# Relational graph layer with edge attention, then weighted neighbour layer, both normalized

A Trainium2 kernel in raw Bass, and a series of changes to it. Each change is traced through the code, then its result is given.

Edges are cut into chunks of 128, four chunks to a group, and the node tables are first built in DRAM. For each group GpSimd gathers source and destination rows, Tensor looks up relation coefficients and repeats them into `rep_ps`, Vector multiplies them by the turned source rows into `z`, and Tensor contracts `z` with the bases into messages. Scalar evaluates the attention and copies PSUM results out, Vector spreads weighted messages, and Tensor scatters them into `acc` while Scalar records the counts after each chunk. The groups overlap in slots: slot t expands group t, forms messages of group t - 1 and scatters group t - 2, with two SBUF buffers per stage and counted semaphores as the only order between engines. The last edge per node, a layer norm, and a second gather and scatter pass weighted by edge, normalized again, then give the output.

## The inputs

The reference program's inputs, by name, type and shape:

~~~text
x: float32 [3125, 32]
src: int32 [53125]
dst: int32 [53125]
edge_type_86: int32 [53125]
edge_weight: float32 [53125]
L0_gnn_weight: float32 [16, 32, 32]
L0_gnn_w_comp: float32 [86, 16]
L0_gnn_self_loop_weight: float32 [32, 32]
L0_gnn_A1_w: float32 [32, 32]
L0_gnn_A1_b: float32 [32]
L0_gnn_A2_w: float32 [32, 32]
L0_gnn_A2_b: float32 [32]
L0_gnn_rel_emb: float32 [86, 32]
~~~

## The kernel

This version passes the check below.

~~~python
from contextlib import ExitStack
import numpy as np
import concourse.bass as bass
import concourse.mybir as mybir
from concourse.alu_op_type import AluOpType as ALU
F32 = mybir.dt.float32
BF16 = mybir.dt.bfloat16
I32 = mybir.dt.int32
U32 = mybir.dt.uint32
ACT = mybir.ActivationFunctionType
AX = mybir.AxisListType.X
P = 128
D = 32
NB = 16
EPS = 1e-5
SLOTS = 25
HALF = 13
HS = 2 * HALF
GC = 4
KT = NB * D // P
BPT = P // D
KEY = 4096
RECIP, SHIFT = 5243, 17
VW = HALF * D
MW = VW + HALF
LW = D + 1
SRCW = P + D
TABW = 3 * D
def graph_kernel(nc, x, src, dst, etype, weight, bases, w_comp, self_w, a1_w, a1_b, a2_w, a2_b, rel_emb, out):
    N, E, R = x.shape[0], src.shape[0], w_comp.shape[0]
    ROWS = N // SLOTS
    PAD = N
    assert N == ROWS * SLOTS and ROWS < P and MW == HALF * LW
    CH = -(-E // (P * GC)) * GC
    GROUPS = CH // GC
    NBLK = 4
    BR = CH // NBLK
    FULL = E // P
    TAIL = E - FULL * P
    LASTROWS = FULL - (NBLK - 1) * BR
    assert CH == BR * NBLK and LASTROWS == BR - 1 and GROUPS % 2 == 0
    NT = -(-SLOTS // 4)
    SQ = 5
    QS = SLOTS // SQ
    src_tab = nc.dram_tensor("src_tab", [P * SLOTS, SRCW], F32).ap()
    dst_tab = nc.dram_tensor("dst_tab", [P * SLOTS, D], F32).ap()
    self_tab = nc.dram_tensor("self_tab", [P * SLOTS, D], F32).ap()
    x1_tab = nc.dram_tensor("x1_tab", [P * SLOTS, LW], F32).ap()
    chunk_tab = nc.dram_tensor("chunk_tab", [CH, 2 * P], F32).ap()
    type_tab = nc.dram_tensor("type_tab", [CH, P], BF16).ap()
    ctx = ExitStack()
    with ctx:
        def sb(name, shape, dt=F32):
            return ctx.enter_context(nc.sbuf_tensor(name, shape, dt))
        def sem(name):
            return ctx.enter_context(nc.semaphore(name))
        def need(eng, s, n):
            if not (isinstance(n, int) and n <= 0):
                eng.wait_ge(s, n)
        ident_i = sb("ident_i", [P, P], I32)
        ident = sb("ident", [P, P])
        iota_k = sb("iota_k", [P, 2 * P])
        iota_lo = sb("iota_lo", [P, HALF])
        type_id = sb("type_id", [P, 1])
        rep_i = sb("rep_i", [3 * NB, NB, D], I32)
        rep = sb("rep", [3 * NB, KT * P], BF16)
        node_id = sb("node_id", [P, SLOTS])
        pos_key = sb("pos_key", [P, P])
        eps_t = sb("eps_t", [P, 1])
        zeros = sb("zeros", [P, P], BF16)
        zrow = sb("zrow", [P, 512], BF16)
        x_sb = sb("x_sb", [P, SLOTS, D])
        src_n = sb("src_n", [BR, NBLK, P], I32)
        dst_n = sb("dst_n", [BR, NBLK, P], I32)
        typ_n = sb("typ_n", [BR, NBLK, P], I32)
        wgt_n = sb("wgt_n", [BR, NBLK, P])
        src_nf = sb("src_nf", [BR, NBLK, P])
        chunk_n = sb("chunk_n", [BR, NBLK, 2 * P])
        typ_nb = sb("typ_nb", [BR, NBLK, P], BF16)
        idx_all = sb("idx_all", [P, 2, CH], U32)
        scratch = sb("scratch", [P, 4, 2 * CH])
        n_f, row_f, slot_f, half_f = (scratch[:, i, :].rearrange("p (a c) -> p a c", a=2) for i in range(4))
        keyed = scratch[:, :, :].rearrange("p i c -> p (i c)")[:, 0:SLOTS * P].rearrange("p (s e) -> p s e", s=SLOTS)
        q_i = sb("q_i", [P, 2, CH], I32)
        k_all = sb("k_all", [P, 2, CH])
        lo_all = sb("lo_all", [P, 2, CH])
        w_all = sb("w_all", [P, CH])
        small_raw = sb("small_raw", [R, 3 * NB])
        small_res = sb("small_res", [R, 2, 3 * NB])
        small_bf = sb("small_bf", [R, 3, 3 * NB], BF16)
        rel_p = sb("rel_p", [R, 3, D], BF16)
        comp_p = sb("comp_p", [R, 3, NB], BF16)
        base_w = sb("base_w", [P, KT, D])
        a_raw = sb("a_raw", [P, 2, D])
        prod_w = sb("prod_w", [P, 4, TABW])
        bias_t = sb("bias_t", [P, 2, D])
        xT = sb("xT", [P, NT, P])
        dst_rows = sb("dst_rows", [P, SLOTS, D])
        self_rows = sb("self_rows", [P, SLOTS, D])
        stage = [sb(f"stage{i}", [P, 2, GC], U32) for i in range(2)]
        types_b = [sb(f"types_b{i}", [R, GC * P], BF16) for i in range(2)]
        type_hot = [sb(f"type_hot{i}", [R, GC * P], BF16) for i in range(2)]
        gx = [sb(f"gx{i}", [P, GC, SRCW]) for i in range(2)]
        gy = [sb(f"gy{i}", [P, GC, D]) for i in range(2)]
        compT = [sb(f"compT{i}", [3 * NB, GC * P], BF16) for i in range(2)]
        xsT = [sb(f"xsT{i}", [P, GC * P]) for i in range(2)]
        z_rows = sb("z_rows", [P, SLOTS * 2 * P])
        z = [z_rows[:, i * KT * GC * P:(i + 1) * KT * GC * P].rearrange("p (k e) -> p k e", k=KT) for i in range(2)]
        rows = z_rows[:, :].rearrange("p (s e) -> p s e", s=SLOTS)
        msgT = [sb(f"msgT{i}", [P, P]) for i in range(2)]
        yr = [sb(f"yr{i}", [P, GC, D]) for i in range(2)]
        prod = [sb(f"prod{i}", [P, GC, D]) for i in range(2)]
        score = [sb(f"score{i}", [P, GC]) for i in range(2)]
        score_r = [sb(f"score_r{i}", [P, GC]) for i in range(2)]
        att = [sb(f"att{i}", [P, GC]) for i in range(2)]
        att_lo = [sb(f"att_lo{i}", [P, GC, HALF]) for i in range(2)]
        row_hot = [sb(f"row_hot{i}", [P, GC, 2 * P]) for i in range(2)]
        spread = [sb(f"spread{i}", [P, GC, MW]) for i in range(2)]
        counts = sb("counts", [P, CH * HS])
        src_rows = counts[:, 0:SLOTS * SRCW].rearrange("p (s c) -> p s c", c=SRCW)
        before = sb("before", [P, 2, CH])
        last_f = sb("last_f", [P, SLOTS])
        last_chunk = sb("last_chunk", [P, SLOTS], U32)
        key_f = sb("key_f", [P, SLOTS])
        key_u = sb("key_u", [P, SLOTS], U32)
        last_src = sb("last_src", [P, SLOTS], U32)
        curr = sb("curr", [P, SLOTS, D])
        has_in = sb("has_in", [P, SLOTS])
        h0 = sb("h0", [P, SLOTS, D])
        h1 = sb("h1", [P, SLOTS, D])
        mean = sb("mean", [P, SLOTS])
        cen = sb("cen", [P, SLOTS, D])
        sq = sb("sq", [P, SLOTS, D])
        var = sb("var", [P, SLOTS])
        std = sb("std", [P, SLOTS])
        rstd = sb("rstd", [P, SLOTS])
        x1 = sb("x1", [P, SLOTS, LW])
        y_out = sb("y_out", [P, SLOTS, D])
        dst_stage = [sb(f"dst_stage{i}", [P, GC], U32) for i in range(2)]
        g1 = [sb(f"g1{i}", [P, GC, LW]) for i in range(2)]
        slot_hot = [sb(f"slot_hot{i}", [P, GC, HALF]) for i in range(2)]
        acc = ctx.enter_context(nc.psum_tensor("acc", [P, 2, 512], F32))
        rep_ps = ctx.enter_context(nc.psum_tensor("rep_ps", [P, 2, 512], F32))
        comp_ps = ctx.enter_context(nc.psum_tensor("comp_ps", [P, 512], F32))
        xs_ps = ctx.enter_context(nc.psum_tensor("xs_ps", [P, 512], F32))
        msgT_ps = ctx.enter_context(nc.psum_tensor("msgT_ps", [P, P], F32))
        rel_msg_ps = ctx.enter_context(nc.psum_tensor("rel_msg_ps", [P, 4, GC, D], F32))
        rel_ps, msg_ps = rel_msg_ps[:, 0:2, :, :], rel_msg_ps[:, 2:4, :, :]
        pool_const = sem("pool_const")
        dve_const = sem("dve_const")
        pads_set = sem("pads_set")
        idx_loaded = sem("idx_loaded")
        wgt_loaded = sem("wgt_loaded")
        x_loaded = sem("x_loaded")
        par_loaded = sem("par_loaded")
        small_loaded = sem("small_loaded")
        base_loaded = sem("base_loaded")
        types_stored = sem("types_stored")
        chunk_stored = sem("chunk_stored")
        src_stored = sem("src_stored")
        dst_stored = sem("dst_stored")
        self_stored = sem("self_stored")
        nat_ready = sem("nat_ready")
        typ_ready = sem("typ_ready")
        prep_pe = sem("prep_pe")
        xT_copied = sem("xT_copied")
        tab_ready = sem("tab_ready")
        idx_ready = sem("idx_ready")
        dve = sem("dve")
        parts_ready = sem("parts_ready")
        weights_ready = sem("weights_ready")
        types_loaded = [sem(f"types_loaded{i}") for i in range(2)]
        type_hot_ready = sem("type_hot_ready")
        staged = sem("staged")
        turns = sem("turns")
        gathered = [sem(f"gathered{i}") for i in range(2)]
        comp_ready = sem("comp_ready")
        comp_copied = sem("comp_copied")
        xs_ready = sem("xs_ready")
        xs_copied = sem("xs_copied")
        rel_ready = sem("rel_ready")
        rep_ready = sem("rep_ready")
        z_ready = sem("z_ready")
        msgT_ready = sem("msgT_ready")
        msgT_copied = sem("msgT_copied")
        msg_ready = sem("msg_ready")
        yr_ready = sem("yr_ready")
        prod_ready = sem("prod_ready")
        score_ready = sem("score_ready")
        relu_ready = sem("relu_ready")
        att_ready = sem("att_ready")
        lo_ready = sem("lo_ready")
        att_lo_ready = sem("att_lo_ready")
        hot_ready = sem("hot_ready")
        spread_ready = sem("spread_ready")
        scattered = sem("scattered")
        counted = sem("counted")
        last_ready = sem("last_ready")
        rows_in = [sem(f"rows_in{i}") for i in range(QS)]
        last_src_ready = sem("last_src_ready")
        curr_in = sem("curr_in")
        acc_read = sem("acc_read")
        acc_cleared = sem("acc_cleared")
        var_ready = sem("var_ready")
        std_ready = sem("std_ready")
        x1_ready = sem("x1_ready")
        x1_stored = sem("x1_stored")
        staged1 = sem("staged1")
        gathered1 = [sem(f"gathered1{i}") for i in range(2)]
        slot_ready1 = sem("slot_ready1")
        hot_ready1 = sem("hot_ready1")
        spread_ready1 = sem("spread_ready1")
        scattered1 = sem("scattered1")
        out_ready = sem("out_ready")
        out_stored = sem("out_stored")
        block = ctx.enter_context(nc.Block())
        def pairs(eng, first, last, step):
            with eng.Fori(first // 2, last // 2) as i:
                for b in range(2):
                    step(2 * i + b, b)
        def slots(eng, slot):
            slot(0, 0, 0, mid=False, old=False)
            slot(1, 1, 0, old=False)
            slot(2, 0, 1)
            slot(3, 1, 1)
            with eng.Fori(2, GROUPS // 2 - 1) as i:
                for b in range(2):
                    slot(2 * i + b, b, i)
            slot(GROUPS - 2, 0, GROUPS // 2 - 1)
            slot(GROUPS - 1, 1, GROUPS // 2 - 1, ahead=False)
            slot(GROUPS, 0, GROUPS // 2, new=False, ahead=False)
            slot(GROUPS + 1, 1, GROUPS // 2, new=False, mid=False, ahead=False)
        @block.sync
        def _(sp):
            nblk = "(b r) e -> r b e"
            def load_edges(tile, ap, s):
                full = ap[0:(NBLK - 1) * BR * P].rearrange("(b r e) -> r b e", r=BR, e=P)
                sp.dma_start(tile[:, 0:NBLK - 1, :], full).then_inc(s, 16)
                rest = ap[(NBLK - 1) * BR * P:FULL * P].rearrange("(r e) -> r e", e=P)
                sp.dma_start(tile[0:LASTROWS, NBLK - 1, :], rest).then_inc(s, 16)
                sp.dma_start(tile[LASTROWS:BR, NBLK - 1, 0:TAIL],
                             ap[FULL * P:E].rearrange("(r e) -> r e", r=1)).then_inc(s, 16)
            sp.wait_ge(pads_set, 6)
            sp.dma_start(x_sb[0:ROWS, :, :], x.rearrange("(r s) f -> r s f", s=SLOTS)).then_inc(x_loaded, 16)
            load_edges(src_n, src, idx_loaded)
            load_edges(dst_n, dst, idx_loaded)
            load_edges(typ_n, etype, idx_loaded)
            load_edges(wgt_n, weight, wgt_loaded)
            for q in range(4):
                rs = slice(q * D, (q + 1) * D)
                sp.dma_start(a_raw[rs, 0, :], a1_w).then_inc(par_loaded, 16)
                sp.dma_start(a_raw[rs, 1, :], a2_w).then_inc(par_loaded, 16)
                sp.dma_start(prod_w[rs, q, 2 * D:3 * D], self_w).then_inc(par_loaded, 16)
            sp.dma_start(bias_t[:, 0, :], a1_b.rearrange("(r f) -> r f", r=1).to_broadcast([P, D])).then_inc(par_loaded, 16)
            sp.dma_start(bias_t[:, 1, :], a2_b.rearrange("(r f) -> r f", r=1).to_broadcast([P, D])).then_inc(par_loaded, 16)
            sp.dma_start(small_raw[:, 0:D], rel_emb).then_inc(small_loaded, 16)
            sp.dma_start(small_raw[:, D:D + NB], w_comp).then_inc(small_loaded, 16)
            sp.dma_start(base_w[:, :, :], bases.rearrange("b i o -> (b i) o").rearrange("(k m) o -> m k o", k=KT)
                         ).then_inc(base_loaded, 16)
            sp.wait_ge(typ_ready, 1)
            sp.dma_start(type_tab.rearrange(nblk, b=NBLK), typ_nb[:, :, :]).then_inc(types_stored, 16)
            sp.wait_ge(tab_ready, BPT + 3 * NT)
            for tab, tile, s in ((src_tab, src_rows, src_stored), (dst_tab, dst_rows, dst_stored),
                                 (self_tab, self_rows, self_stored)):
                sp.dma_start(tab.rearrange("(r s) f -> r (s f)", s=SLOTS),
                             tile[:, :, :].rearrange("p s f -> p (s f)")).then_inc(s, 16)
            sp.wait_ge(nat_ready, 2)
            sp.dma_start(chunk_tab.rearrange(nblk, b=NBLK), chunk_n[:, :, :]).then_inc(chunk_stored, 16)
            sp.wait_ge(types_stored, 16)
            def load_types(t, b):
                need(sp, type_hot_ready, t - 1)
                sp.dma_start(types_b[b][:, :],
                             type_tab[bass.ds(t * GC, GC), :].rearrange("(a c) e -> a (c e)", a=1).to_broadcast([R, GC * P])
                             ).then_inc(types_loaded[b], 16)
            load_types(0, 0)
            load_types(1, 1)
            pairs(sp, 2, GROUPS, load_types)
            sp.wait_ge(x1_ready, 1)
            sp.dma_start(x1_tab.rearrange("(r s) f -> r (s f)", s=SLOTS),
                         x1[:, :, :].rearrange("p s f -> p (s f)")).then_inc(x1_stored, 16)
            sp.wait_ge(out_ready, 1)
            sp.dma_start(out.rearrange("(r s) f -> r (s f)", s=SLOTS),
                         y_out[0:ROWS, :, :].rearrange("p s f -> p (s f)")).then_inc(out_stored, 16)
            for s in (types_stored, chunk_stored, src_stored, dst_stored, self_stored, x1_stored, out_stored):
                sp.wait_ge(s, 16)
        @block.gpsimd
        def _(pool):
            g = nc.gpsimd
            small = dict(allow_small_or_imprecise_dtypes=True)
            g.iota(ident_i[:, :], [[1, P]], base=0, channel_multiplier=-1).then_inc(pool_const, 1)
            g.iota(rep_i[:, :, :], [[1, NB], [0, D]], base=0, channel_multiplier=-1).then_inc(pool_const, 1)
            g.iota(iota_k[:, :], [[1, 2 * P]], base=0, channel_multiplier=0, **small).then_inc(pool_const, 1)
            g.iota(iota_lo[:, :], [[1, HALF]], base=0, channel_multiplier=0, **small).then_inc(pool_const, 1)
            g.iota(type_id[:, :], [[0, 1]], base=0, channel_multiplier=1, **small).then_inc(pool_const, 1)
            g.iota(node_id[:, :], [[1, SLOTS]], base=0, channel_multiplier=SLOTS, **small).then_inc(pool_const, 1)
            g.iota(pos_key[:, :], [[KEY, P]], base=0, channel_multiplier=0, **small).then_inc(pool_const, 1)
            pool.wait_ge(src_stored, 16)
            pool.wait_ge(dst_stored, 16)
            pool.wait_ge(idx_ready, 1)
            def gather_group(t, b, done):
                need(pool, gathered[b], done)
                g.tensor_copy(stage[b][:, :, :], idx_all[:, :, bass.ds(t * GC, GC)]).then_inc(staged, 1)
                need(pool, prod_ready, t - 1)
                need(pool, xs_ready, t - 1)
                pool.wait_ge(staged, t + 1)
                pool.sem_inc(turns, 1)
                for j in range(GC):
                    g.indirect_dma_start(gx[b][:, j, :], None, src_tab,
                                         bass.IndirectOffsetOnAxis(stage[b][:, 0, j:j + 1], 0)).then_inc(gathered[b], 16)
                    g.indirect_dma_start(gy[b][:, j, :], None, dst_tab,
                                         bass.IndirectOffsetOnAxis(stage[b][:, 1, j:j + 1], 0)).then_inc(gathered[b], 16)
            gather_group(0, 0, 0)
            gather_group(1, 1, 0)
            with pool.Fori(1, GROUPS // 2) as i:
                for b in range(2):
                    gather_group(2 * i + b, b, i * (32 * GC))
            pool.wait_ge(chunk_stored, 16)
            pool.wait_ge(self_stored, 16)
            pool.wait_ge(last_ready, 1)
            for s in range(SLOTS):
                g.indirect_dma_start(rows[:, s, :], None, chunk_tab,
                                     bass.IndirectOffsetOnAxis(last_chunk[:, s:s + 1], 0)).then_inc(rows_in[s // SQ], 16)
            for s in range(SLOTS):
                if s % SQ == 0:
                    pool.wait_ge(last_src_ready, s // SQ + 1)
                g.indirect_dma_start(curr[:, s, :], None, self_tab,
                                     bass.IndirectOffsetOnAxis(last_src[:, s:s + 1], 0)).then_inc(curr_in, 16)
            pool.wait_ge(x1_stored, 16)
            def gather_group1(t, b, done):
                need(pool, gathered1[b], done)
                g.tensor_copy(dst_stage[b][:, :], idx_all[:, 1, bass.ds(t * GC, GC)]).then_inc(staged1, 1)
                need(pool, spread_ready1, (t - 1) * GC)
                pool.wait_ge(staged1, t + 1)
                pool.sem_inc(turns, 1)
                for j in range(GC):
                    g.indirect_dma_start(g1[b][:, j, :], None, x1_tab,
                                         bass.IndirectOffsetOnAxis(dst_stage[b][:, j:j + 1], 0)).then_inc(gathered1[b], 16)
            gather_group1(0, 0, 0)
            gather_group1(1, 1, 0)
            with pool.Fori(1, GROUPS // 2) as i:
                for b in range(2):
                    gather_group1(2 * i + b, b, i * (16 * GC))
        @block.tensor
        def _(pe):
            te = nc.tensor
            pe.wait_ge(dve_const, 1)
            pe.wait_ge(nat_ready, 2)
            pe.wait_ge(wgt_loaded, 48)
            for ps, tile in ((acc[:, 0, :], src_nf[:, :, :]), (acc[:, 1, :], chunk_n[:, :, 0:P]),
                             (comp_ps[:, :], wgt_n[:, :, :])):
                for b in range(NBLK):
                    m = te.transpose(ps[:, b * BR:(b + 1) * BR], tile[:, b, :], ident[0:BR, 0:BR])
                m.then_inc(prep_pe, 1)
            pe.wait_ge(x_loaded, 16)
            pe.wait_ge(weights_ready, 1)
            for j in range(NT):
                ns = min(4, SLOTS - 4 * j)
                if j >= 2:
                    pe.wait_ge(xT_copied, j - 1)
                te.transpose(xs_ps[0:ns * D, (j % 2) * P:(j % 2) * P + P],
                             x_sb[:, 4 * j:4 * j + ns, :].rearrange("p s f -> p (s f)"), ident[:, :]
                             ).then_inc(prep_pe, 1)
                pe.wait_ge(xT_copied, j + 1)
                if j >= 2:
                    pe.wait_ge(tab_ready, BPT + 3 * (j - 1))
                te.matmul(rep_ps[:, j % 2, 0:ns * TABW], xT[0:ns * D, j, :],
                          prod_w[0:ns * D, 0:ns, :].rearrange("p s c -> p (s c)"),
                          start=True, stop=True).then_inc(prep_pe, 1)
            pe.wait_ge(idx_ready, 1)
            for h in range(2):
                m = te.matmul(acc[:, h, 0:MW], zeros[:, :], zrow[:, 0:MW], start=True, stop=True)
            m.then_inc(acc_cleared, 1)
            pe.wait_ge(tab_ready, BPT + 3 * NT)
            pe.wait_ge(parts_ready, 1)
            pe.wait_ge(base_loaded, 16)
            def look_up_comp(t, b):
                pe.wait_ge(type_hot_ready, t + 1)
                need(pe, comp_copied, t)
                te.matmul(comp_ps[0:3 * NB, :], comp_p[:, :, :].rearrange("r a c -> r (a c)"), type_hot[b][:, :],
                          start=True, stop=True).then_inc(comp_ready, 1)
            def turn_x(t, b, chunks, got):
                if chunks[0] == 0:
                    need(pe, xs_copied, t)
                    pe.wait_ge(gathered[b], got)
                for j in chunks:
                    m = te.transpose(xs_ps[:, j * P:(j + 1) * P], gx[b][:, j, 0:P], ident[:, :])
                if chunks[-1] == GC - 1:
                    m.then_inc(xs_ready, 1)
            def look_up_rel(t, b):
                need(pe, yr_ready, t)
                for j in range(GC):
                    for a in range(3):
                        m = te.matmul(rel_ps[:, b, j, :], type_hot[b][:, j * P:(j + 1) * P], rel_p[:, a, :],
                                      start=(a == 0), stop=(a == 2))
                m.then_inc(rel_ready, 1)
            def repeat_comp(t, b, k):
                if k == 0:
                    pe.wait_ge(comp_copied, t + 1)
                need(pe, z_ready, t * KT + k - 1)
                te.matmul(rep_ps[:, k % 2, :], rep[:, k * P:(k + 1) * P], compT[b][:, :],
                          start=True, stop=True).then_inc(rep_ready, 1)
            def scatter(t, b, j):
                if j == 0:
                    pe.wait_ge(hot_ready, t + 1)
                pe.wait_ge(spread_ready, t * GC + j + 1)
                need(pe, counted, t * GC + j)
                for h in range(2):
                    m = te.matmul(acc[:, h, 0:MW], row_hot[b][:, j, h * P:(h + 1) * P], spread[b][:, j, :],
                                  start=False, stop=True, skip_group_check=True)
                m.then_inc(scattered, 1)
            def messages(t, b, k):
                if k == 0:
                    pe.wait_ge(z_ready, (t + 1) * KT)
                    need(pe, msgT_copied, t)
                for j in range(GC):
                    m = te.matmul(msgT_ps[j * D:(j + 1) * D, :], base_w[:, k, :], z[b][:, k, j * P:(j + 1) * P],
                                  start=(k == 0), stop=(k == KT - 1))
                if k == KT - 1:
                    m.then_inc(msgT_ready, 1)
            def turn_messages(t, b):
                pe.wait_ge(msgT_copied, t + 1)
                te.transpose(msg_ps[:, b, :, :].rearrange("p c f -> p (c f)"), msgT[b][:, :], ident[:, :]
                             ).then_inc(msg_ready, 1)
            def slot(t, b, half, new=True, mid=True, old=True, ahead=True):
                got = (half + 1 if b == 0 else half + 2) * (32 * GC)
                for j in range(GC):
                    if new:
                        repeat_comp(t, b, j)
                    if mid:
                        messages(t - 1, 1 - b, j)
                    if ahead and j == 1:
                        look_up_comp(t + 1, 1 - b)
                    if ahead and j >= 2:
                        turn_x(t + 1, 1 - b, (0, 1) if j == 2 else (2, 3), got)
                    if old:
                        scatter(t - 2, b, j)
                if ahead:
                    look_up_rel(t + 1, 1 - b)
                if mid:
                    turn_messages(t - 1, 1 - b)
            look_up_comp(0, 0)
            turn_x(0, 0, range(GC), 32 * GC)
            look_up_rel(0, 0)
            slots(pe, slot)
            pe.wait_ge(acc_read, 1)
            pe.wait_ge(counted, CH)
            for h in range(2):
                m = te.matmul(acc[:, h, 0:MW], zeros[:, :], zrow[:, 0:MW], start=True, stop=True)
            m.then_inc(acc_cleared, 1)
            def scatter1(t, b):
                pe.wait_ge(hot_ready1, t + 1)
                for j in range(GC):
                    pe.wait_ge(spread_ready1, t * GC + (j + 1))
                    for h in range(2):
                        m = te.matmul(acc[:, h, 0:MW], row_hot[b][:, j, h * P:(h + 1) * P], spread[b][:, j, :],
                                      start=False, stop=True, skip_group_check=True)
                    m.then_inc(scattered1, 1)
            with pe.Fori(0, GROUPS // 2) as i:
                for b in range(2):
                    scatter1(2 * i + b, b)
        @block.scalar
        def _(act):
            sc = nc.scalar
            def copy_comp(t, b):
                act.wait_ge(comp_ready, t + 1)
                need(act, rep_ready, (t - 1) * KT)
                sc.activation(compT[b][:, :], comp_ps[0:3 * NB, :], ACT.Copy).then_inc(comp_copied, 1)
            def copy_xs(t, b):
                act.wait_ge(xs_ready, t + 1)
                need(act, z_ready, (t - 1) * KT)
                sc.activation(xsT[b][:, :], xs_ps[:, :], ACT.Copy).then_inc(xs_copied, 1)
            def count(t, j):
                c = t * GC + j
                act.wait_ge(scattered, c + 1)
                sc.activation(counts[:, bass.ds(c * HS, HS)].rearrange("p (h l) -> p h l", h=2),
                              acc[:, :, VW:MW], ACT.Copy).then_inc(counted, 1)
            def attention(t, b):
                act.wait_ge(score_ready, t + 1)
                sc.activation(score_r[b][:, :], score[b][:, :], ACT.Relu, scale=float(D) ** -0.5).then_inc(relu_ready, 1)
                act.wait_ge(relu_ready, t + 1)
                need(act, att_lo_ready, t - 1)
                sc.activation(att[b][:, :], score_r[b][:, :], ACT.Tanh).then_inc(att_ready, 1)
            def slot(t, b, half, new=True, mid=True, old=True, ahead=True):
                if old:
                    count(t - 2, 0)
                    count(t - 2, 1)
                if new:
                    attention(t, b)
                if ahead:
                    copy_comp(t + 1, 1 - b)
                if old:
                    count(t - 2, 2)
                if mid:
                    act.wait_ge(msgT_ready, t)
                    need(act, msg_ready, t - 2)
                    sc.activation(msgT[1 - b][:, :], msgT_ps[:, :], ACT.Copy).then_inc(msgT_copied, 1)
                if ahead:
                    copy_xs(t + 1, 1 - b)
                if old:
                    count(t - 2, 3)
            copy_comp(0, 0)
            copy_xs(0, 0)
            slots(act, slot)
            for n in range(2):
                act.wait_ge(var_ready, n + 1)
                sc.activation(std[:, :], var[:, :], ACT.Sqrt, bias=eps_t[:, 0:1], scale=1.0 / D).then_inc(std_ready, 1)
        @block.vector
        def _(ve):
            v = nc.vector
            done = [0]
            def link(ins):
                done[0] += 1
                ins.then_inc(dve, 1)
                ve.wait_ge(dve, done[0])
            def slots_b(ap, n=D):
                return ap.unsqueeze(2).to_broadcast([P, ap.shape[1], n])
            v.memset(src_n[:, NBLK - 1, :], PAD).then_inc(pads_set, 1)
            v.memset(dst_n[:, NBLK - 1, :], PAD).then_inc(pads_set, 1)
            v.memset(typ_n[:, NBLK - 1, :], 0).then_inc(pads_set, 1)
            v.memset(wgt_n[:, NBLK - 1, :], 0.0).then_inc(pads_set, 1)
            v.memset(x_sb[96:P, :, :], 0.0).then_inc(pads_set, 1)
            v.memset(zeros[:, :], 0.0)
            v.memset(zrow[:, :], 0.0)
            v.memset(eps_t[:, :], EPS)
            v.memset(x1[:, :, D:LW], 1.0)
            v.memset(prod_w[:, :, :], 0.0).then_inc(pads_set, 1)
            ve.wait_ge(pool_const, 7)
            v.tensor_scalar(ident[:, :], ident_i[:, :], 0.0, None, ALU.is_equal).then_inc(dve_const, 1)
            link(v.tensor_scalar(rep_i[:, :, :], rep_i[:, :, :], NB - 1, None, ALU.bitwise_and))
            link(v.tensor_scalar(rep[:, :], rep_i[:, :, :].rearrange("p b f -> p (b f)"), 0.0, None, ALU.is_equal))
            ve.wait_ge(idx_loaded, 3 * 48)
            v.tensor_copy(typ_nb[:, :, :], typ_n[:, :, :]).then_inc(typ_ready, 1)
            v.tensor_copy(chunk_n[:, :, 0:P], dst_n[:, :, :]).then_inc(nat_ready, 1)
            link(v.tensor_copy(src_nf[:, :, :], src_n[:, :, :]))
            v.tensor_tensor(chunk_n[:, :, P:2 * P], src_nf[:, :, :],
                            pos_key[0:BR, :].unsqueeze(1).to_broadcast([BR, NBLK, P]), ALU.add).then_inc(nat_ready, 1)
            ve.wait_ge(par_loaded, 14 * 16)
            for q in range(4):
                rs = slice(q * D, (q + 1) * D)
                v.transpose(prod_w[rs, q, 0:D], a_raw[rs, 0, :])
                m = v.transpose(prod_w[rs, q, D:2 * D], a_raw[rs, 1, :])
            m.then_inc(weights_ready, 1)
            ve.wait_ge(x_loaded, 16)
            for r in range(BPT):
                v.tensor_copy(src_rows[:, :, r * D:(r + 1) * D], x_sb[:, :, :]).then_inc(tab_ready, 1)
            for j in range(NT):
                ns = min(4, SLOTS - 4 * j)
                s = slice(4 * j, 4 * j + ns)
                ve.wait_ge(prep_pe, 4 + 2 * j)
                v.tensor_copy(xT[0:ns * D, j, :], xs_ps[0:ns * D, (j % 2) * P:(j % 2) * P + P]).then_inc(xT_copied, 1)
                ve.wait_ge(prep_pe, 5 + 2 * j)
                got = rep_ps[:, j % 2, 0:ns * TABW].rearrange("p (s c) -> p s c", c=TABW)
                bias = [bias_t[:, a, :].unsqueeze(1).to_broadcast([P, ns, D]) for a in range(2)]
                v.tensor_tensor(src_rows[:, s, P:SRCW], got[:, :, 0:D], bias[0], ALU.add).then_inc(tab_ready, 1)
                v.tensor_tensor(dst_rows[:, s, :], got[:, :, D:2 * D], bias[1], ALU.add).then_inc(tab_ready, 1)
                v.tensor_copy(self_rows[:, s, :], got[:, :, 2 * D:3 * D]).then_inc(tab_ready, 1)
            ve.wait_ge(prep_pe, 3)
            for a in range(2):
                v.tensor_copy(idx_all[:, a, :], acc[:, a, 0:CH])
                link(v.tensor_copy(n_f[:, a, :], acc[:, a, 0:CH]))
            v.tensor_copy(w_all[:, :], comp_ps[:, 0:CH])
            link(v.tensor_scalar(q_i[:, :, :], n_f[:, :, :], float(RECIP), None, ALU.mult))
            link(v.tensor_scalar(q_i[:, :, :], q_i[:, :, :], SHIFT, None, ALU.logical_shift_right))
            link(v.tensor_copy(row_f[:, :, :], q_i[:, :, :]))
            link(v.scalar_tensor_tensor(slot_f[:, :, :], row_f[:, :, :], -float(SLOTS), n_f[:, :, :], ALU.mult, ALU.add))
            link(v.tensor_scalar(half_f[:, :, :], slot_f[:, :, :], float(HALF), None, ALU.is_ge))
            link(v.scalar_tensor_tensor(k_all[:, :, :], half_f[:, :, :], float(P), row_f[:, :, :], ALU.mult, ALU.add))
            link(v.scalar_tensor_tensor(lo_all[:, :, :], half_f[:, :, :], -float(HALF), slot_f[:, :, :],
                                        ALU.mult, ALU.add))
            v.memset(has_in[:, :], 0.0).then_inc(idx_ready, 1)
            ve.wait_ge(small_loaded, 32)
            link(v.tensor_copy(small_bf[:, 0, :], small_raw[:, :]))
            link(v.tensor_tensor(small_res[:, 0, :], small_raw[:, :], small_bf[:, 0, :], ALU.subtract))
            link(v.tensor_copy(small_bf[:, 1, :], small_res[:, 0, :]))
            link(v.tensor_tensor(small_res[:, 1, :], small_res[:, 0, :], small_bf[:, 1, :], ALU.subtract))
            link(v.tensor_copy(small_bf[:, 2, :], small_res[:, 1, :]))
            v.tensor_copy(rel_p[:, :, :], small_bf[:, :, 0:D])
            link(v.tensor_copy(comp_p[:, :, :], small_bf[:, :, D:D + NB]))
            v.memset(last_f[:, :], 0.0).then_inc(parts_ready, 1)
            def type_one_hot(t, b, got):
                ve.wait_ge(types_loaded[b], got)
                need(ve, rel_ready, t - 1)
                v.tensor_scalar(type_hot[b][:, :], types_b[b][:, :], type_id[0:R, 0:1], None,
                                ALU.is_equal).then_inc(type_hot_ready, 1)
            def times_x(t, b, k):
                ve.wait_ge(rep_ready, t * KT + (k + 1))
                if k == 0:
                    ve.wait_ge(xs_copied, t + 1)
                    need(ve, msgT_ready, t - 1)
                v.tensor_tensor(z[b][:, k, :], rep_ps[:, k % 2, :], xsT[b][:, :], ALU.mult).then_inc(z_ready, 1)
            def one_hots(t, b, a, hot, lo, hot_sem, lo_sem):
                c = bass.ds(t * GC, GC)
                v.tensor_tensor(lo, iota_lo[:, :].unsqueeze(1).to_broadcast([P, GC, HALF]),
                                lo_all[:, a, c].unsqueeze(2).to_broadcast([P, GC, HALF]),
                                ALU.is_equal).then_inc(lo_sem, 1)
                v.tensor_tensor(hot, iota_k[:, :].unsqueeze(1).to_broadcast([P, GC, 2 * P]),
                                k_all[:, a, c].unsqueeze(2).to_broadcast([P, GC, 2 * P]),
                                ALU.is_equal).then_inc(hot_sem, 1)
            def spread_msg(t, b, j):
                if j == 0:
                    ve.wait_ge(msg_ready, t + 1)
                    ve.wait_ge(att_lo_ready, t + 1)
                v.tensor_tensor(spread[b][:, j, 0:VW].rearrange("p (l f) -> p l f", f=D),
                                att_lo[b][:, j, :].unsqueeze(2).to_broadcast([P, HALF, D]),
                                msg_ps[:, b, j, :].unsqueeze(1).to_broadcast([P, HALF, D]),
                                ALU.mult).then_inc(spread_ready, 1)
            def slot(t, b, half, new=True, mid=True, old=True, ahead=True):
                if old:
                    spread_msg(t - 2, b, 0)
                if new:
                    times_x(t, b, 0)
                    ve.wait_ge(rel_ready, t + 1)
                    ve.wait_ge(gathered[b], (half + 1) * (32 * GC))
                    v.tensor_tensor(yr[b][:, :, :], rel_ps[:, b, :, :], gy[b][:, :, :], ALU.add).then_inc(yr_ready, 1)
                if ahead:
                    type_one_hot(t + 1, 1 - b, (half + 1 if b == 1 else half) * 16 + 16)
                if old:
                    spread_msg(t - 2, b, 1)
                if new:
                    ve.wait_ge(yr_ready, t + 1)
                    v.tensor_tensor(prod[b][:, :, :], yr[b][:, :, :], gx[b][:, :, P:SRCW], ALU.mult
                                    ).then_inc(prod_ready, 1)
                    times_x(t, b, 1)
                    ve.wait_ge(prod_ready, t + 1)
                    need(ve, relu_ready, t - 1)
                    v.tensor_reduce(score[b][:, :], prod[b][:, :, :], AX, ALU.add).then_inc(score_ready, 1)
                if old:
                    spread_msg(t - 2, b, 2)
                if new:
                    times_x(t, b, 2)
                if old:
                    spread_msg(t - 2, b, 3)
                if new:
                    times_x(t, b, 3)
                if mid:
                    u, c = t - 1, 1 - b
                    need(ve, scattered, (u - 1) * GC)
                    one_hots(u, c, 1, row_hot[c][:, :, :], spread[c][:, :, VW:MW], hot_ready, lo_ready)
                    ve.wait_ge(att_ready, u + 1)
                    ve.wait_ge(lo_ready, u + 1)
                    v.tensor_tensor(att_lo[c][:, :, :], spread[c][:, :, VW:MW],
                                    att[c][:, :].unsqueeze(2).to_broadcast([P, GC, HALF]), ALU.mult
                                    ).then_inc(att_lo_ready, 1)
            type_one_hot(0, 0, 16)
            slots(ve, slot)
            ve.wait_ge(counted, CH)
            cnt = counts[:, :].rearrange("p (c s) -> p s c", s=HS)
            for s in range(SLOTS):
                link(v.tensor_scalar(before[:, s % 2, :], cnt[:, s, :], counts[:, (CH - 1) * HS + s:(CH - 1) * HS + s + 1],
                                     0.0, ALU.is_lt, ALU.add, accum_out=last_f[:, s:s + 1]))
            v.tensor_copy(last_chunk[:, :], last_f[:, :]).then_inc(last_ready, 1)
            ve.wait_ge(scattered, CH)
            v.tensor_scalar(has_in[:, :], counts[:, (CH - 1) * HS:(CH - 1) * HS + SLOTS], 0.0, None, ALU.is_gt)
            v.tensor_copy(h0[:, 0:HALF, :], acc[:, 0, 0:VW].rearrange("p (l f) -> p l f", f=D))
            link(v.tensor_copy(h0[:, HALF:SLOTS, :],
                               acc[:, 1, 0:(SLOTS - HALF) * D].rearrange("p (l f) -> p l f", f=D)))
            v.memset(score[0][:, :], 0.0).then_inc(acc_read, 1)
            for q in range(QS):
                ss = slice(q * SQ, (q + 1) * SQ)
                ve.wait_ge(rows_in[q], 16 * SQ)
                for s in range(q * SQ, (q + 1) * SQ):
                    m = v.scalar_tensor_tensor(keyed[:, s, :], rows[:, s, 0:P], node_id[:, s:s + 1], rows[:, s, P:2 * P],
                                               ALU.is_equal, ALU.mult)
                link(m)
                link(v.tensor_reduce(key_f[:, ss], keyed[:, ss, :], AX, ALU.max))
                link(v.tensor_copy(key_u[:, ss], key_f[:, ss]))
                v.tensor_scalar(last_src[:, ss], key_u[:, ss], KEY - 1, None, ALU.bitwise_and).then_inc(last_src_ready, 1)
            def layer_norm(h, o, n):
                link(v.tensor_reduce(mean[:, :], h[:, :, :], AX, ALU.add))
                link(v.tensor_scalar(mean[:, :], mean[:, :], 1.0 / D, None, ALU.mult))
                link(v.tensor_tensor(cen[:, :, :], h[:, :, :], slots_b(mean[:, :]), ALU.subtract))
                link(v.tensor_tensor(sq[:, :, :], cen[:, :, :], cen[:, :, :], ALU.mult))
                v.tensor_reduce(var[:, :], sq[:, :, :], AX, ALU.add).then_inc(var_ready, 1)
                ve.wait_ge(std_ready, n)
                link(v.reciprocal(rstd[:, :], std[:, :]))
                link(v.tensor_tensor(o, cen[:, :, :], slots_b(rstd[:, :]), ALU.mult))
            ve.wait_ge(curr_in, 16 * SLOTS)
            link(v.tensor_tensor(h1[:, :, :], h0[:, :, :], curr[:, :, :], ALU.add))
            link(v.scalar_tensor_tensor(h0[:, :, :], h1[:, :, :], 0.0, slots_b(has_in[:, :]), ALU.max, ALU.mult))
            link(v.tensor_tensor(h1[:, :, :], h0[:, :, :], x_sb[:, :, :], ALU.add))
            layer_norm(h1, x1[:, :, 0:D], 1)
            v.memset(score[0][:, :], 0.0).then_inc(x1_ready, 1)
            def spread1(t, b, got, reuse):
                if reuse:
                    ve.wait_ge(scattered1, (t - 1) * GC)
                c = bass.ds(t * GC, GC)
                one_hots(t, b, 0, row_hot[b][:, :, :], slot_hot[b][:, :, :], hot_ready1, slot_ready1)
                ve.wait_ge(slot_ready1, t + 1)
                v.tensor_tensor(att_lo[b][:, :, :], slot_hot[b][:, :, :],
                                w_all[:, c].unsqueeze(2).to_broadcast([P, GC, HALF]), ALU.mult).then_inc(att_lo_ready, 1)
                ve.wait_ge(att_lo_ready, t + (GROUPS + 1))
                ve.wait_ge(gathered1[b], got)
                for j in range(GC):
                    v.tensor_tensor(spread[b][:, j, :].rearrange("p (l f) -> p l f", f=LW),
                                    att_lo[b][:, j, :].unsqueeze(2).to_broadcast([P, HALF, LW]),
                                    g1[b][:, j, :].unsqueeze(1).to_broadcast([P, HALF, LW]),
                                    ALU.mult).then_inc(spread_ready1, 1)
            spread1(0, 0, 16 * GC, False)
            spread1(1, 1, 16 * GC, False)
            with ve.Fori(1, GROUPS // 2) as i:
                for b in range(2):
                    spread1(2 * i + b, b, (i + 1) * (16 * GC), True)
            ve.wait_ge(scattered1, CH)
            for h, n in ((0, HALF), (1, SLOTS - HALF)):
                part = acc[:, h, 0:n * LW].rearrange("p (l f) -> p l f", f=LW)
                ss = slice(h * HALF, h * HALF + n)
                v.tensor_tensor(h0[:, ss, :], part[:, :, 0:D], x1[:, ss, 0:D], ALU.add)
                link(v.tensor_tensor(h1[:, ss, :], x1[:, ss, 0:D], part[:, :, D:LW].to_broadcast([P, n, D]), ALU.mult))
            link(v.tensor_tensor(h0[:, :, :], h0[:, :, :], h1[:, :, :], ALU.subtract))
            layer_norm(h0, y_out[:, :, :], 2)
            v.memset(score[0][:, :], 0.0).then_inc(out_ready, 1)
_INS = ["x", "src", "dst", "edge_type_86", "edge_weight", "L0_gnn_weight", "L0_gnn_w_comp", "L0_gnn_self_loop_weight",
        "L0_gnn_A1_w", "L0_gnn_A1_b", "L0_gnn_A2_w", "L0_gnn_A2_b", "L0_gnn_rel_emb"]
def kernel(**inputs):
    import numpy as _np
    import concourse.bacc as _bacc
    from concourse import mybir as _mybir
    from concourse.bass_utils import run_bass_kernel_spmd as _run
    nc = _bacc.Bacc("TRN2", target_bir_lowering=False, num_devices=1)
    arrays, args = {}, []
    for name in _INS:
        a = _np.ascontiguousarray(inputs[name])
        arrays[f"in_{name}_dram"] = a
        args.append(nc.dram_tensor(f"in_{name}_dram", a.shape, _mybir.dt.from_np(a.dtype), kind="ExternalInput").ap())
    shape = tuple(inputs["x"].shape)
    out = nc.dram_tensor("out_0_dram", shape, _mybir.dt.float32, kind="ExternalOutput").ap()
    graph_kernel(nc, *args, out)
    r = _run(nc, [arrays], core_ids=[0])
    return r.results[0]["out_0_dram"]
~~~

## The check

Each version is built for the chip and then run in the instruction-level simulator with its race detector on. The run must end, and the outputs must be finite and agree with the reference within bounds. A version can fail by a data race (a PSUM bank conflict among them), a semaphore race, a deadlock, NaN or inf, wrong values, a read of memory that it has not written, or a refusal by the build. The simulator fills memory that was never written with NaN and refuses most reads of bytes that still belong to an earlier tile.

## Change 1, to the kernel above

~~~diff
--- before.py
+++ after.py
@@ -221,9 +221,7 @@
         def slots(eng, slot):
             slot(0, 0, 0, mid=False, old=False)
             slot(1, 1, 0, old=False)
-            slot(2, 0, 1)
-            slot(3, 1, 1)
-            with eng.Fori(2, GROUPS // 2 - 1) as i:
+            with eng.Fori(1, GROUPS // 2 - 1) as i:
                 for b in range(2):
                     slot(2 * i + b, b, i)
             slot(GROUPS - 2, 0, GROUPS // 2 - 1)
@@ -373,20 +371,16 @@
             pe.wait_ge(tab_ready, BPT + 3 * NT)
             pe.wait_ge(parts_ready, 1)
             pe.wait_ge(base_loaded, 16)
-            def look_up_comp(t, b):
+            def lookups(t, b, got):
                 pe.wait_ge(type_hot_ready, t + 1)
                 need(pe, comp_copied, t)
                 te.matmul(comp_ps[0:3 * NB, :], comp_p[:, :, :].rearrange("r a c -> r (a c)"), type_hot[b][:, :],
                           start=True, stop=True).then_inc(comp_ready, 1)
-            def turn_x(t, b, chunks, got):
-                if chunks[0] == 0:
-                    need(pe, xs_copied, t)
-                    pe.wait_ge(gathered[b], got)
-                for j in chunks:
+                need(pe, xs_copied, t)
+                pe.wait_ge(gathered[b], got)
+                for j in range(GC):
                     m = te.transpose(xs_ps[:, j * P:(j + 1) * P], gx[b][:, j, 0:P], ident[:, :])
-                if chunks[-1] == GC - 1:
-                    m.then_inc(xs_ready, 1)
-            def look_up_rel(t, b):
+                m.then_inc(xs_ready, 1)
                 need(pe, yr_ready, t)
                 for j in range(GC):
                     for a in range(3):
@@ -422,25 +416,18 @@
                 te.transpose(msg_ps[:, b, :, :].rearrange("p c f -> p (c f)"), msgT[b][:, :], ident[:, :]
                              ).then_inc(msg_ready, 1)
             def slot(t, b, half, new=True, mid=True, old=True, ahead=True):
-                got = (half + 1 if b == 0 else half + 2) * (32 * GC)
                 for j in range(GC):
                     if new:
                         repeat_comp(t, b, j)
                     if mid:
                         messages(t - 1, 1 - b, j)
-                    if ahead and j == 1:
-                        look_up_comp(t + 1, 1 - b)
-                    if ahead and j >= 2:
-                        turn_x(t + 1, 1 - b, (0, 1) if j == 2 else (2, 3), got)
                     if old:
                         scatter(t - 2, b, j)
                 if ahead:
-                    look_up_rel(t + 1, 1 - b)
+                    lookups(t + 1, 1 - b, (half + 1 if b == 0 else half + 2) * (32 * GC))
                 if mid:
                     turn_messages(t - 1, 1 - b)
-            look_up_comp(0, 0)
-            turn_x(0, 0, range(GC), 32 * GC)
-            look_up_rel(0, 0)
+            lookups(0, 0, 32 * GC)
             slots(pe, slot)
             pe.wait_ge(acc_read, 1)
             pe.wait_ge(counted, CH)
@@ -461,11 +448,10 @@
         @block.scalar
         def _(act):
             sc = nc.scalar
-            def copy_comp(t, b):
+            def copy_lookups(t, b):
                 act.wait_ge(comp_ready, t + 1)
                 need(act, rep_ready, (t - 1) * KT)
                 sc.activation(compT[b][:, :], comp_ps[0:3 * NB, :], ACT.Copy).then_inc(comp_copied, 1)
-            def copy_xs(t, b):
                 act.wait_ge(xs_ready, t + 1)
                 need(act, z_ready, (t - 1) * KT)
                 sc.activation(xsT[b][:, :], xs_ps[:, :], ACT.Copy).then_inc(xs_copied, 1)
@@ -486,20 +472,17 @@
                     count(t - 2, 1)
                 if new:
                     attention(t, b)
-                if ahead:
-                    copy_comp(t + 1, 1 - b)
                 if old:
                     count(t - 2, 2)
                 if mid:
                     act.wait_ge(msgT_ready, t)
                     need(act, msg_ready, t - 2)
                     sc.activation(msgT[1 - b][:, :], msgT_ps[:, :], ACT.Copy).then_inc(msgT_copied, 1)
-                if ahead:
-                    copy_xs(t + 1, 1 - b)
                 if old:
                     count(t - 2, 3)
-            copy_comp(0, 0)
-            copy_xs(0, 0)
+                if ahead:
+                    copy_lookups(t + 1, 1 - b)
+            copy_lookups(0, 0)
             slots(act, slot)
             for n in range(2):
                 act.wait_ge(var_ready, n + 1)
@@ -612,8 +595,6 @@
                     ve.wait_ge(rel_ready, t + 1)
                     ve.wait_ge(gathered[b], (half + 1) * (32 * GC))
                     v.tensor_tensor(yr[b][:, :, :], rel_ps[:, b, :, :], gy[b][:, :, :], ALU.add).then_inc(yr_ready, 1)
-                if ahead:
-                    type_one_hot(t + 1, 1 - b, (half + 1 if b == 1 else half) * 16 + 16)
                 if old:
                     spread_msg(t - 2, b, 1)
                 if new:
@@ -632,6 +613,8 @@
                     spread_msg(t - 2, b, 3)
                 if new:
                     times_x(t, b, 3)
+                if ahead:
+                    type_one_hot(t + 1, 1 - b, (half + 1 if b == 1 else half) * 16 + 16)
                 if mid:
                     u, c = t - 1, 1 - b
                     need(ve, scattered, (u - 1) * GC)
~~~

The change merges the Tensor lookups into one `lookups` at slot end, merges the Scalar copies into `copy_lookups`, moves `type_one_hot` after the last `times_x`, and starts the loop in `slots` at 1. Two things are to be checked: whether the waits among `lookups`, `type_one_hot` and `copy_lookups` form no cycle, and whether every wait count in that loop is valid from its first iteration.

In slot t, `lookups(t + 1, ...)` follows Tensor's four `repeat_comp` calls and awaits `type_hot_ready` at t + 2. Vector raises that after `times_x(t, b, 3)`, which awaits `rep_ready` at 4t + 4, reached by those calls. The scatters between them await `spread_msg(t - 2, b, j)`, which precedes `times_x(t, b, j)`. `lookups` also awaits `comp_copied` and `xs_copied` at t + 1, from the `copy_lookups` closing Scalar's slot t - 1, and `yr_ready` at t + 1, raised before `times_x(t, b, 1)`. `copy_lookups(t + 1, ...)` closes Scalar's slot t and awaits this `lookups`, with `rep_ready` and `z_ready` only at 4t. Every arrow leads to an earlier step, so no cycle forms.

The loop's first slot is now t = 2, an expression, so `need` emits every wait. The smallest counts are `counted` at (t - 2) * GC = 0, `scattered` at (u - 1) * GC = 0 and `msg_ready` at t - 2 = 0, all met by a fresh semaphore. `gathered[1]` is awaited at 256 for groups 1 and 3, eight DMAs of 16 each; `types_loaded[1]` at 32 for the same two. All counts are valid.

Verdict: it passes the check.

Result: the version passed the check.

## Change 2, on top of change 1

~~~diff
--- before.py
+++ after.py
@@ -298,7 +298,7 @@
             def gather_group(t, b, done):
                 need(pool, gathered[b], done)
                 g.tensor_copy(stage[b][:, :, :], idx_all[:, :, bass.ds(t * GC, GC)]).then_inc(staged, 1)
-                need(pool, prod_ready, t - 1)
+                need(pool, score_ready, t - 1)
                 need(pool, xs_ready, t - 1)
                 pool.wait_ge(staged, t + 1)
                 pool.sem_inc(turns, 1)
@@ -381,7 +381,7 @@
                 for j in range(GC):
                     m = te.transpose(xs_ps[:, j * P:(j + 1) * P], gx[b][:, j, 0:P], ident[:, :])
                 m.then_inc(xs_ready, 1)
-                need(pe, yr_ready, t)
+                need(pe, yr_ready, t - 1)
                 for j in range(GC):
                     for a in range(3):
                         m = te.matmul(rel_ps[:, b, j, :], type_hot[b][:, j * P:(j + 1) * P], rel_p[:, a, :],
@@ -469,10 +469,10 @@
             def slot(t, b, half, new=True, mid=True, old=True, ahead=True):
                 if old:
                     count(t - 2, 0)
-                    count(t - 2, 1)
                 if new:
                     attention(t, b)
                 if old:
+                    count(t - 2, 1)
                     count(t - 2, 2)
                 if mid:
                     act.wait_ge(msgT_ready, t)
@@ -598,17 +598,17 @@
                 if old:
                     spread_msg(t - 2, b, 1)
                 if new:
+                    times_x(t, b, 1)
                     ve.wait_ge(yr_ready, t + 1)
                     v.tensor_tensor(prod[b][:, :, :], yr[b][:, :, :], gx[b][:, :, P:SRCW], ALU.mult
                                     ).then_inc(prod_ready, 1)
-                    times_x(t, b, 1)
-                    ve.wait_ge(prod_ready, t + 1)
-                    need(ve, relu_ready, t - 1)
-                    v.tensor_reduce(score[b][:, :], prod[b][:, :, :], AX, ALU.add).then_inc(score_ready, 1)
                 if old:
                     spread_msg(t - 2, b, 2)
                 if new:
                     times_x(t, b, 2)
+                    ve.wait_ge(prod_ready, t + 1)
+                    need(ve, relu_ready, t - 1)
+                    v.tensor_reduce(score[b][:, :], prod[b][:, :, :], AX, ALU.add).then_inc(score_ready, 1)
                 if old:
                     spread_msg(t - 2, b, 3)
                 if new:
~~~

The change lowers the `yr_ready` count in `lookups` by one, gates gathers on `score_ready`, moves one Scalar `count` behind `attention`, and delays the Vector product and score. Two things are to be checked: whether Vector's `yr` reads of `rel_ps` are ordered before `lookups` writes that bank, and whether `score_ready` can reach the count `attention` awaits with only `count(t - 2, 0)` done.

`lookups(t + 1, ...)` now asks `yr_ready` only at t, while Vector's `yr` step of group t reads `rel_ps[:, b, :, :]` in the bank being written. Its first line, however, awaits `type_hot_ready` at t + 2. In Vector's slot t, `ve.wait_ge(yr_ready, t + 1)` stands before the product, and `type_one_hot(t + 1, ...)` stands after it. Reaching t + 2 therefore implies that the `yr` read of group t has finished. The `msg_ps` reads in the same bank are closed by `scatter(t - 2, b, 3)`, which awaits `spread_ready` at 4(t - 2) + 4. The bank is free when `lookups` writes.

Vector's score now follows `times_x(t, b, 2)`, which needs `rep_ready` at 4t + 3. Tensor issues `repeat_comp(t, b, 2)` after `scatter(t - 2, b, 1)` and before `scatter(t - 2, b, 2)`. The former asks `counted` at 4(t - 2) + 1, which `count(t - 2, 0)` gives; only the latter asks for `count(t - 2, 1)`, behind `attention`. The score can be raised.

`gather_group(t, ...)` asks `score_ready` at t - 1, raised in Vector's slot t - 2, after the product read `gx[b]`.

Verdict: it passes the check.

Result: the version passed the check.

## Change 3, on top of change 2

~~~diff
--- before.py
+++ after.py
@@ -143,9 +143,10 @@
         rep_ps = ctx.enter_context(nc.psum_tensor("rep_ps", [P, 2, 512], F32))
         comp_ps = ctx.enter_context(nc.psum_tensor("comp_ps", [P, 512], F32))
         xs_ps = ctx.enter_context(nc.psum_tensor("xs_ps", [P, 512], F32))
-        msgT_ps = ctx.enter_context(nc.psum_tensor("msgT_ps", [P, P], F32))
-        rel_msg_ps = ctx.enter_context(nc.psum_tensor("rel_msg_ps", [P, 4, GC, D], F32))
-        rel_ps, msg_ps = rel_msg_ps[:, 0:2, :, :], rel_msg_ps[:, 2:4, :, :]
+        msg_bank = ctx.enter_context(nc.psum_tensor("msg_bank", [P, 3, GC, D], F32))
+        msgT_ps = msg_bank[:, 0, :, :].rearrange("p c f -> p (c f)")
+        msg_ps = msg_bank[:, 1:3, :, :]
+        rel_ps = ctx.enter_context(nc.psum_tensor("rel_ps", [P, 2, GC, D], F32))
         pool_const = sem("pool_const")
         dve_const = sem("dve_const")
         pads_set = sem("pads_set")
~~~

The change regroups PSUM so that `msgT_ps` and `msg_ps` become parts of one tensor, `msg_bank`, and `rel_ps` becomes a tensor of its own. Two things are to be checked: whether `lookups`, waiting for `yr_ready` at t - 1, writes `rel_ps` only after the reads it must follow, and whether `messages` writes `msgT_ps` only when no `spread_msg` is reading `msg_ps` in the same bank.

`rel_ps` now has a bank of its own, in which `lookups(t + 1, ...)` writes half 1 - b. Vector reads half b for group t and raises `yr_ready` to t + 1, waits for that count before its product, and only later issues `type_one_hot(t + 1, ...)`. `lookups` begins by awaiting `type_hot_ready` at t + 2, so both halves' reads are finished. This place holds with `yr_ready` at t - 1.

`msg_bank` holds 384 fp32 per partition, 1536 bytes, so `msgT_ps` and `msg_ps` share one bank. In slot 2 Tensor's `messages(1, 1, 0)` awaits `z_ready` at 8 and `msgT_copied` at 1. Vector's `times_x(1, 1, 3)` and Scalar's copy gave both in slot 1. Its first matmul writes `msgT_ps` partitions 0-31.

Vector's `spread_msg(0, 0, 0)` awaits `msg_ready` at 1 and `att_lo_ready` at 1, then reads `msg_ps` on all 128 partitions. Tensor awaits its `spread_ready` only in `scatter(0, 0, 0)`, after `messages`. Neither waits for the other. The Trainium skill ("PSUM — Partial Sum Buffer") calls this a collision even on disjoint bytes, and a chip raises an error for it too.

Verdict: it fails with a data race.

Result: the version failed with a data race.

~~~text
PsumBankConflict: PSUM bank conflict (core 0): DVE READ(msg_bank) and the earlier PE WRITE(msg_bank) both use PSUM bank 6, partitions 0-31, and nothing orders them: the earlier instruction is PE instruction #106 and engine DVE is only synchronized with PE instructions through #104. Two engines may not access one 2048-byte PSUM bank within the same 32-partition quadrant at the same time, reads included and whether or not their bytes overlap (here partitions 0-31 on PE and 0-127 on DVE): the bank is one single-ported RAM per partition and the hardware does not arbitrate. On trn2 the NEFF runs to completion and NRT reports TRAINIUM_NC_ERROR_TYPE_PSUM_COLLISION (NRT_EXEC_COMPLETED_WITH_ERR, code 1004), a colliding read can return corrupted data and a colliding Activation or DVE write is mostly dropped; measured for every pairing of a PE write, an Activation read or write and a DVE read or write in one block, clean across quadrants and across banks. Order the two with a semaphore wait, or put them on different banks. (neuron-cc's scheduler fences such pairs, in a pass concourse does not run; Tile serializes the accesses to each PSUM bank.)
[cut]
~~~

## Change 4, on top of change 2

~~~diff
--- before.py
+++ after.py
@@ -144,8 +144,8 @@
         comp_ps = ctx.enter_context(nc.psum_tensor("comp_ps", [P, 512], F32))
         xs_ps = ctx.enter_context(nc.psum_tensor("xs_ps", [P, 512], F32))
         msgT_ps = ctx.enter_context(nc.psum_tensor("msgT_ps", [P, P], F32))
-        rel_msg_ps = ctx.enter_context(nc.psum_tensor("rel_msg_ps", [P, 4, GC, D], F32))
-        rel_ps, msg_ps = rel_msg_ps[:, 0:2, :, :], rel_msg_ps[:, 2:4, :, :]
+        msg_ps = ctx.enter_context(nc.psum_tensor("msg_ps", [P, 2, GC, D], F32))
+        rel_ps = ctx.enter_context(nc.psum_tensor("rel_ps", [P, 2, GC, D], F32))
         pool_const = sem("pool_const")
         dve_const = sem("dve_const")
         pads_set = sem("pads_set")
@@ -381,7 +381,7 @@
                 for j in range(GC):
                     m = te.transpose(xs_ps[:, j * P:(j + 1) * P], gx[b][:, j, 0:P], ident[:, :])
                 m.then_inc(xs_ready, 1)
-                need(pe, yr_ready, t - 1)
+                need(pe, yr_ready, t)
                 for j in range(GC):
                     for a in range(3):
                         m = te.matmul(rel_ps[:, b, j, :], type_hot[b][:, j * P:(j + 1) * P], rel_p[:, a, :],
@@ -583,6 +583,7 @@
                 if j == 0:
                     ve.wait_ge(msg_ready, t + 1)
                     ve.wait_ge(att_lo_ready, t + 1)
+                    need(ve, scattered, (t - 1) * GC)
                 v.tensor_tensor(spread[b][:, j, 0:VW].rearrange("p (l f) -> p l f", f=D),
                                 att_lo[b][:, j, :].unsqueeze(2).to_broadcast([P, HALF, D]),
                                 msg_ps[:, b, j, :].unsqueeze(1).to_broadcast([P, HALF, D]),
~~~

The change splits `rel_msg_ps` into separate tensors `msg_ps` and `rel_ps`, restores the `yr_ready` count of t in `lookups`, and adds a `scattered` wait to `spread_msg`. Two things are to be checked: whether all PSUM tensors together fit the eight banks, and whether the count `(t - 1) * GC` awaited in `spread_msg` is a valid one in every iteration of the loop in `slots`.

`acc` and `rep_ps` are each `[P, 2, 512]` in fp32, two banks apiece, which makes four. `comp_ps` and `xs_ps` hold 512 fp32 each, which makes six. `msgT_ps` holds 512 bytes per partition, and `msg_ps` and `rel_ps` hold 2 * GC * D * 4 = 1024 bytes each. A PSUM tensor takes whole 2 KiB banks, so `msgT_ps` is the seventh and `msg_ps` the eighth. The Trainium skill ("PSUM — Partial Sum Buffer") gives eight banks per partition. By bytes all would fit, 14848 of 16384, but `rel_ps` asks for a ninth bank. In the version it starts from, `rel_msg_ps` held both in one.

`slots` begins its loop at i = 1, so slot t = 2 calls `spread_msg` for group 0. There `need(ve, scattered, (t - 1) * GC)` asks for (0 - 1) * 4 = -4. The value is a loop expression, so the `isinstance(n, int)` test does not drop it. That is not a valid count; from group 1 on it is 0 or more.

The tensors are allocated before `nc.Block()` opens and any wait is emitted, so the build stops at `rel_ps` and never reaches that wait.

Verdict: the build refuses it.

Result: the version was refused by the build.

~~~text
AssertionError: ran out of PSUM while allocating tensor rel_ps (dt.float32[128, 2, 4, 32])
  line 711, in kernel: graph_kernel(nc, *args, out)
  line 148, in graph_kernel: rel_ps = ctx.enter_context(nc.psum_tensor("rel_ps", [P, 2, GC, D], F32))
~~~
